# A change to a kernel

A Trainium2 kernel in raw Bass. Each change is traced through the code before it is run; then its result is given, and at the end why.

## The inputs

From the reference program:

~~~python
kernel_name = 'mk_early_fusion_d1_tok_img256_r4_07d63d'
~~~

The reference program's inputs, by name, type and shape:

~~~text
x: float32 [8, 1, 1024, 64]
txt: float32 [8, 512, 64]
L0_tok_d_gamma_batched: float32 [1024, 1024]
L0_tok_Wq: float32 [64, 64]
L0_tok_bq: float32 [64]
L0_tok_Wk: float32 [64, 64]
L0_tok_bk: float32 [64]
L0_tok_Wv: float32 [64, 64]
L0_tok_bv: float32 [64]
L0_tok_Wo: float32 [64, 64]
L0_tok_bo: float32 [64]
L0_tok_prelu_a: float32 []
L0_attn_fw_norm: float32 [64]
L0_attn_fw_in_proj: float32 [256, 64]
L0_attn_fw_conv_w: float32 [128, 4]
L0_attn_fw_conv_b: float32 [128]
L0_attn_fw_x_proj: float32 [36, 128]
L0_attn_fw_dt_w: float32 [128, 4]
L0_attn_fw_dt_b: float32 [128]
L0_attn_fw_A_log: float32 [128, 16]
L0_attn_fw_D: float32 [128]
L0_attn_fw_out_proj: float32 [64, 128]
L0_attn_bw_norm: float32 [64]
L0_attn_bw_in_proj: float32 [256, 64]
L0_attn_bw_conv_w: float32 [128, 4]
L0_attn_bw_conv_b: float32 [128]
L0_attn_bw_x_proj: float32 [36, 128]
L0_attn_bw_dt_w: float32 [128, 4]
L0_attn_bw_dt_b: float32 [128]
L0_attn_bw_A_log: float32 [128, 16]
L0_attn_bw_D: float32 [128]
L0_attn_bw_out_proj: float32 [64, 128]
L0_ffn_attention_mask: float32 [8, 1, 1, 1024]
L0_ffn_wr: float32 [64, 1]
L0_ffn_br: float32 [1]
L0_ffn_w1: float32 [64, 256]
L0_ffn_b1: float32 [256]
L0_ffn_w2: float32 [256, 64]
L0_ffn_b2: float32 [64]
~~~

## The kernel

This version passes the check below. Parts that the changes do not touch are left out, as marked.

~~~python
from contextlib import ExitStack
import concourse.bass as bass
import concourse.mybir as mybir
from concourse.alu_op_type import AluOpType as ALU
F32 = mybir.dt.float32
BF16 = mybir.dt.bfloat16
ACT = mybir.ActivationFunctionType
AX_X = mybir.AxisListType.X
P = 128
NB = 8
DM = 64
TI = 1024
TX = 512
L = TI + TX
NT = L // P
NI = TI // P
DI = 128
NS = 16
RK = 4
CH = 512
NC = L // CH
# ... lines 22 to 25 left out
KK = L // 2 - 1
EPS = 1e-5
HEAD, TAIL, PROJ = list(range(5)), list(range(5, 20)), [20]
ACT_HEAD = ["x0", "x0u", "x1", "x1u", "q0", "k0", "q1", "k1", "v", "r0", "r1"]
ACT_TAIL = [f"X{i}{h}" for i in range(3) for h in "lu"] + [f"s{i}" for i in range(12)]
# ... lines 31 to 38 stand in the diff
        return
    eng.wait_ge(sem, value)
def uses(where):
    return {"first": HEAD + PROJ, "mid": HEAD + TAIL + PROJ, "after": TAIL}[where]
def where_is(b):
    return {0: "first", NB: "after"}.get(b, "mid") if isinstance(b, int) else "mid"
def g_index(b, k):
    w = where_is(b)
    before = 0 if w == "first" else len(uses("first")) + len(uses("mid")) * (b - 1)
    return before + uses(w).index(k)
# ... lines 49 to 55 left out
def build(nc, T, out):
    with ExitStack() as ctx:
        def sb(name, shape, dt=F32):
            return ctx.enter_context(nc.sbuf_tensor(name, shape, dt))
        def sem(name):
            return ctx.enter_context(nc.semaphore(name))
        psum = ctx.enter_context(nc.psum_tensor("psum", [P, 8, 512], F32))
        bank = [psum[:, i, :] for i in range(8)]
        conv_dram = nc.dram_tensor("conv_scratch", (NB, 2, DI, L), F32, kind="Internal").ap()
        gate_dram = nc.dram_tensor("gate_scratch", (NB, 2, DI, L), F32, kind="Internal").ap()
        resid = sb("resid", [P, NB, NT, DM])
        ident = sb("ident", [P, P])
# ... lines 68 to 71 left out
        ones_row = sb("ones_row", [1, P])
# ... lines 73 to 77 left out
        a_neg = sb("a_neg", [DI, 2, NS])
        vecs = sb("vecs", [P, 2, 8])
        CB, DTB, DSK, NRM, CW = range(5)
# ... lines 81 to 88 stand in the diff
        ones_b = sb("ones_b", [P, P], BF16)
        rings = sb("rings", [P, 12, L])
        decay, drive, h, c_all = (rings[:, 2 * i:2 * i + 2, :] for i in range(4))
        y_part = rings[:, 8:12, :]
        xc_in = sb("xc_in", [P, 2, L])
        zs_in = sb("zs_in", [P, L])
        delta = sb("delta", [P, 2, L])
        du = sb("du", [P, 2, L])
        soft = sb("soft", [P, L])
        parts = sb("parts", [96, 2, L], BF16)
# ... lines 99 to 101 left out
        y_skip = sb("y_skip", [P, L])
        flat = rings[:, :, :].rearrange("p r t -> p (r t)")
        def carve(ap, start, *dims):
            size = 1
            for n in dims:
                size *= n
            part = ap[:, start:start + size]
            if len(dims) == 2:
                part = part.rearrange("p (a b) -> p a b", a=dims[0])
            return part, start + size
        gamma_t, at_ = carve(flat, 0, NI, TI)
        x_t, at_ = carve(flat, at_, TI)
        q_t, at_ = carve(flat, at_, TI)
        k_t, at_ = carve(flat, at_, TI)
        q_t, k_t = q_t[0:DM, :], k_t[0:DM, :]
        v_sb, at_ = carve(flat, at_, NI, DM)
        mixed, at_ = carve(flat, at_, 4, 512)
        r_t, at_ = carve(flat, at_, TI)
        x_in, at_ = carve(flat, at_, NI, DM)
        staged, at_ = carve(flat, at_, 4, 512)
        gamma_in, _ = carve(xc_in[:, :, :].rearrange("p r t -> p (r t)"), 0, 2, TI)
        du_flat = du[:, :, :].rearrange("p r t -> p (r t)")
        x_mid, at_ = carve(du_flat, 0, NT, DM)
        x_sq, at_ = carve(du_flat, at_, NT, DM)
        x_rms = du_flat[:, at_:at_ + NT * 2 * DM].rearrange("p (t a d) -> p t a d", t=NT, a=2)
        x_pair = delta[:, :, :].rearrange("p r t -> p (r t)")[:, 0:L + 8]
        zero_b = sb("zero_b", [P, NT], BF16)
        stat = sb("stat", [P, 10, NT])
# ... lines 130 to 133 left out
        dt_w = sb("dt_w", [DI, 2, RK])
        dtw_t = sb("dtw_t", [RK, 2, DI])
        op_w = sb("op_w", [DM, 2, DI])
# ... lines 137 to 153 stand in the diff
        prep_v = sem("prep_vector")
        prep_a = sem("prep_scalar")
        prep_p = sem("prep_tensor")
        prep_e = sem("prep_exp")
        masks = sem("masks_ready")
# ... lines 159 to 168 left out
        sq_root = sem("square_root")
# ... lines 170 to 195 left out
        part_done = sem("c_product")
        summed = sem("state_summed")
        skip_done = sem("skip_added")
# ... lines 199 to 215 stand in the diff
                return resid[:, b, :, :]
            return resid[:, bass.ds(b, 1), :, :].rearrange("p o t d -> p (o t) d")
        def dram_batch(ap, b):
# ... lines 219 to 221 left out
        def dram_b3(ap, b):
            if isinstance(b, int):
                return ap[b]
            return ap[bass.ds(b, 1)].rearrange("o t d -> (o t) d")
        def end_phase(eng, n):
            eng.sem_inc(phase_end, 1)
            eng.wait_ge(phase_end, 5 * n)
        G = bank[5:8]
        RT = bank[4]
        def wait_bank(eng, b, k):
# ... lines 232 to 235 left out
            elif w == "first":
# ... lines 237 to 240 left out
                j = [i for i in uses(ww) if i % 3 == k % 3][-1]
            if j == PROJ[0]:
                at_least(eng, prelu_done, bb + 1)
# ... lines 244 to 250 stand in the diff
            return b + (d + step) // 2, (d + step) % 2
        def state_before(b, d, n, back):
            m = n - back
            return (*at(b, d, m // NS), m % NS)
        @block.sync
        def _(sp):
            jobs = [
                (w_qk[0:DM, 0:DM], T["L0_tok_Wq"]), (w_qk[0:DM, DM:2 * DM], T["L0_tok_Wk"]),
                (w_qk[DM:DM + 1, 0:DM], T["L0_tok_bq"].rearrange("(a d) -> a d", a=1)),
                (w_qk[DM:DM + 1, DM:2 * DM], T["L0_tok_bk"].rearrange("(a d) -> a d", a=1)),
                (w_v[0:DM, :], T["L0_tok_Wv"]),
                (w_v[DM:DM + 1, :], T["L0_tok_bv"].rearrange("(a d) -> a d", a=1)),
                (w_o[0:DM, :], T["L0_tok_Wo"]),
                (w_o[DM:DM + 1, :], T["L0_tok_bo"].rearrange("(a d) -> a d", a=1)),
                (slope_in[:, :], T["L0_tok_prelu_a"]),
# ... lines 266 to 273 stand in the diff
            for d, pre in enumerate(PRE):
                def t(name):
                    return T[f"L0_attn_{pre}_{name}"]
# ... lines 277 to 291 left out
            for dst, src in jobs:
                sp.dma_start(dst, src).then_inc(wl, 16)
            assert len(jobs) == WEIGHTS
            for t in range(NI):
                if t >= 2:
                    sp.wait_ge(gamma_turned, 2 * (t - 1))
                sp.dma_start(gamma_in[:, t % 2, :], T["L0_tok_d_gamma_batched"][t * P:(t + 1) * P, :])\
                    .then_inc(gamma_ld[t % 2], 16)
            def x_load(b):
                src = T["x"][b, 0] if isinstance(b, int) else \
                    T["x"][bass.ds(b, 1)].rearrange("o a t d -> (o a t) d")
                if not (isinstance(b, int) and b == 0):
                    sp.wait_ge(g_full, g_index(b - 1, 1) + 1)
                sp.dma_start(x_in, src.rearrange("(t p) d -> p t d", p=P)).then_inc(x_loaded, 16)
            def stores(b):
                for q in range(12):
                    d, c, z = q // 6, (q % 6) // 2, q % 2
                    sp.wait_ge(act_read, act_value(b + 1, f"s{q}"))
                    dst = dram_batch(gate_dram if z else conv_dram, b)[d, :, c * CH:(c + 1) * CH]
                    sp.dma_start(dst, staged[:, q % 4, :]).then_inc(stored[q % 4], 16)
# ... lines 312 to 320 left out
            for s in stored:
                sp.wait_ge(s, 16 * 3 * NB)
            end_phase(sp, 1)
            def xc_load(b, d):
                at_least(sp, skip_done, NC * (nth(b, d) - 1))
                sp.dma_start(xc_in[:, d, :], dram_batch(conv_dram, b)[d]).then_inc(xc_ld[d], 16)
            def zs_load(b, d):
                at_least(sp, gated, nth(b, d))
                sp.dma_start(zs_in[:, :], dram_batch(gate_dram, b)[d]).then_inc(zs_ld, 16)
# ... lines 330 to 334 left out
            with sp.Fori(1, NB - 1) as b:
                for d in range(2):
                    zs_load(b, d)
                    xc_load(b + 1, d)
# ... lines 339 to 350 stand in the diff
            g.memset(ident[:, :], 0.0).then_inc(s_id, 1)
            pool.wait_ge(s_id, 1)
            g.affine_select(out=ident[:, :], in_=ident[:, :], compare_op=ALU.not_equal, fill=1.0,
                            base=0, pattern=[[-1, P]], channel_multiplier=1).then_inc(s_id, 1)
            for b in range(NB):
                pool.dma_start(resid[:, b, NI:NT, :], T["txt"][b].rearrange("(t p) d -> p t d", p=P))\
                    .then_inc(txt_loaded, 16)
            g.memset(ones_row[:, :], 1.0).then_inc(const, 1)
            g.memset(x_pair[:, :], 0.0)
            g.memset(ones_b[:, :], 1.0)
            g.memset(zero_b[:, :], 0.0)
            g.memset(pick[:, :, :], 0.0)
            g.memset(before[:, :], 1.0).then_inc(const, 1)
            pool.wait_ge(const, 2)
            g.affine_select(out=before[:, :], in_=before[:, :], compare_op=ALU.is_gt, fill=0.0,
# ... lines 366 to 373 left out
            def split(b, d, c):
# ... lines 375 to 377 left out
                g.tensor_tensor(high[:, slot, :], rest[:, slot, :], part_mask[:, 1:2].to_broadcast([96, CH]),
                                ALU.mult).then_inc(part2, 1)
# ... lines 380 to 384 left out
            def gate(b, d):
# ... lines 386 to 388 left out
                g.tensor_tensor(y_skip[:, :], y_skip[:, :], zs_in[:, :], ALU.mult).then_inc(gated, 1)
            def c_product(b, d, n):
# ... lines 391 to 393 left out
                at_least(pool, summed, NC * (i - 3))
                g.tensor_tensor(y_part[:, n % 4, :], h[:, n % 2, :], c_all[:, n % 2, :], ALU.mult)\
                    .then_inc(part_done, 1)
            def direction(b, d, back=True, ahead=True):
                for n in range(NS):
# ... lines 399 to 401 left out
                    if n == GATE_AT and back:
# ... lines 403 to 405 left out
            direction(0, 0, back=False)
            direction(0, 1)
            with pool.Fori(1, NB - 1) as b:
                for d in range(2):
                    direction(b, d)
            direction(NB - 1, 0)
            direction(NB - 1, 1, ahead=False)
# ... lines 413 to 418 stand in the diff
            act.wait_ge(wl, 16 * WEIGHTS)
            act.wait_ge(masks, 2)
            a.activation(a_neg[:, :, :], a_log[:, :, :], ACT.Exp).then_inc(prep_e, 1)
            act.wait_ge(const, 1)
            def tiles_of(ap, i, odd):
                return ap[0:DM, i * 512:(i + 1) * 512].rearrange("p (t o q) -> p t o q", o=2, q=P)[:, :, odd, :]
            def paired(ps, odd):
                return ps[DM * odd:DM * (odd + 1), 0:2 * P].rearrange("p (t q) -> p t q", q=P)
            def item(i, dst, src, scale=None):
                act.wait_ge(prep_p, i + 1)
                if scale is None:
                    return a.activation(dst, src, ACT.Copy)
                return a.activation(dst, src, ACT.Copy, scale=scale)
            for d in range(2):
                i = 7 * d
                bk = [bank[4 + (i + e) % 4] for e in range(7)]
# ... lines 435 to 437 left out
                for part in range(3):
                    last = item(i + 3, bc_rep[:, d, 32 * part:32 * (part + 1)], bk[3][:, RK:RK + 2 * NS])
                last.then_inc(prep_a, 1)
# ... lines 441 to 443 left out
            item(14, slope[:, :], bank[4 + 14 % 4][:, 0:1]).then_inc(prep_a, 1)
            for t in range(NI):
                act.wait_ge(gamma_turned, 2 * t + 1)
                a.activation(gamma_t[:, 0:4, t * P:(t + 1) * P],
                             bank[2 * t % 4][:, :].rearrange("p (s t) -> p s t", s=4), ACT.Copy)\
                    .then_inc(gamma_a, 1)
            def head(b):
                for k in range(2):
                    act.wait_ge(g_full, g_index(b, k) + 1)
                    for odd in range(2):
                        a.activation(tiles_of(x_t, k, odd), paired(G[k % 3], odd), ACT.Copy)\
                            .then_inc(act_read, 1)
                for k in range(2, 4):
                    c = k - 2
                    act.wait_ge(g_full, g_index(b, k) + 1)
                    a.activation(q_t[:, c * 512:(c + 1) * 512], G[k % 3][0:DM, :], ACT.Copy)\
                        .then_inc(act_read, 1)
                    a.activation(k_t[:, c * 512:(c + 1) * 512], G[k % 3][DM:P, :], ACT.Copy)\
                        .then_inc(act_read, 1)
                act.wait_ge(g_full, g_index(b, 4) + 1)
                a.activation(v_sb, G[4 % 3][:, :].rearrange("p (t d) -> p t d", t=NI), ACT.Copy)\
# ... lines 465 to 473 stand in the diff
                    a.activation(r_t[0:DM, h * 512:(h + 1) * 512], RT[0:DM, :], ACT.Copy)\
                        .then_inc(act_read, 1)
            def tail(b, prev):
                for i in range(3):
                    k = 5 + i
                    act.wait_ge(g_full, g_index(b, k) + 1)
                    a.activation(x_pair[0:DM, 3 + i * 512:3 + (i + 1) * 512], G[k % 3][0:DM, :], ACT.Copy)\
                        .then_inc(act_read, 1)
                    a.activation(x_pair[DM:P, 2 + i * 512:2 + (i + 1) * 512], G[k % 3][DM:P, :], ACT.Copy)\
                        .then_inc(act_read, 1)
                for q in range(12):
                    k, d = 8 + q, q // 6
                    act.wait_ge(g_full, g_index(b, k) + 1)
                    at_least(act, stored[q % 4], 16 * (3 * prev + q // 4))
                    bias = 0.0 if q % 2 else vecs[:, d, CB:CB + 1]
                    a.activation(staged[:, q % 4, :], G[k % 3][:, :], ACT.Silu, bias=bias)\
# ... lines 490 to 505 left out
            def raw_abs(b, d, c):
# ... lines 507 to 509 left out
                a.activation(soft[:, c * CH:(c + 1) * CH], bank[7][:, :], ACT.Abs,
                             bias=vecs[:, d, DTB:DTB + 1]).then_inc(abs_done, 1)
            def raw_relu(b, d, c):
                a.activation(delta[:, d, c * CH:(c + 1) * CH], bank[7][:, :], ACT.Relu,
                             bias=vecs[:, d, DTB:DTB + 1]).then_inc(relu_done, 1)
# ... lines 515 to 534 left out
            def direction(b, d, ahead=True):
                for n in range(NS):
# ... lines 537 to 541 left out
                    for c in range(NC):
# ... lines 543 to 545 left out
                        a.activation(c_all[:, n % 2, c * CH:(c + 1) * CH], bank[2 + (NC * n + c) % 2][:, :],
                                     ACT.Copy).then_inc(c_copied, 1)
# ... lines 548 to 570 left out
            with act.Fori(1, NB - 1) as b:
                for d in range(2):
                    direction(b, d)
            direction(NB - 1, 0)
# ... lines 575 to 597 stand in the diff
            def mm(o, lhsT, rhs, start=True, stop=True, **kw):
                return t_.matmul(o, lhsT, rhs, start=start, stop=stop, **kw)
            pe.wait_ge(s_id, 2)
            pe.wait_ge(wl, 16 * WEIGHTS)
            pe.wait_ge(const, 1)
            for d in range(2):
                i = 7 * d
                bk = [bank[4 + (i + e) % 4] for e in range(7)]
                def ready(e, i=i):
                    at_least(pe, prep_a, i + e - 3)
                pe.wait_ge(prep_v, 4 * d + 4)
                for p in range(2):
                    ready(p)
                    t_.transpose(bk[p][:, 0:P], tap_w[:, d, 2 * p:2 * p + 2, :].rearrange("p k i -> p (k i)"),
                                 ident[:, :]).then_inc(prep_p, 1)
                ready(2)
                t_.transpose(bk[2][0:DM, 0:P], in_w[:, d, 1, :], ident[:, :]).then_inc(prep_p, 1)
                ready(3)
                nx = RK + 2 * NS
                t_.transpose(bk[3][:, 0:nx], xp_w[:, d, :], ident[0:nx, 0:nx]).then_inc(prep_p, 1)
                ready(4)
                t_.transpose(bk[4][0:RK, 0:P], dt_w[:, d, :], ident[:, :]).then_inc(prep_p, 1)
                pe.wait_ge(prep_a, i + 5)
                mm(bk[5][:, 0:P], xp_w[0:RK, d, :], dtw_t[:, d, :]).then_inc(prep_p, 1)
                ready(6)
                t_.transpose(bk[6][:, 0:DM], op_w[:, d, :], ident[0:DM, 0:DM]).then_inc(prep_p, 1)
            at_least(pe, prep_a, 14 - 3)
            mm(bank[4 + 14 % 4][:, 0:1], ones_row[:, :], slope_in[:, :]).then_inc(prep_p, 1)
            for t in range(NI):
                pe.wait_ge(gamma_ld[t % 2], 16 * (t // 2 + 1))
                for h in range(2):
                    if t >= 2:
                        pe.wait_ge((gamma_a, gamma_v)[h], t - 1)
                    for s in range(4):
                        last = t_.transpose(bank[(2 * t + h) % 4][:, s * P:(s + 1) * P],
                                            gamma_in[:, t % 2, (4 * h + s) * P:(4 * h + s + 1) * P],
                                            ident[:, :])
                    last.then_inc(gamma_turned, 1)
            pe.wait_ge(prep_a, PREP)
            pe.wait_ge(const, 6)
            pe.wait_ge(masks, 2)
            pe.wait_ge(gamma_a, NI)
            pe.wait_ge(gamma_v, NI)
            def head(b):
                pe.wait_ge(x_loaded, 16 * (b + 1))
                for k in range(2):
                    wait_bank(pe, b, k)
                    for i in range(2):
                        t = 4 * k + 2 * i
                        last = t_.transpose(G[k % 3][:, i * P:(i + 1) * P],
                                            x_in[:, t:t + 2, :].rearrange("p t d -> p (t d)"), ident[:, :])
                    last.then_inc(g_full, 1)
                for k in range(2, 4):
# ... lines 651 to 653 left out
                    mm(G[k % 3][:, :], w_qk[:, :], x_t[0:DM + 1, c * 512:(c + 1) * 512]).then_inc(g_full, 1)
                wait_bank(pe, b, 4)
                for i in range(NI):
                    last = mm(G[4 % 3][:, i * DM:(i + 1) * DM], x_t[0:DM + 1, i * P:(i + 1) * P], w_v[:, :])
                last.then_inc(g_full, 1)
# ... lines 659 to 677 left out
            def tail(b, prev):
                pe.wait_ge(ln, LN_OPS * prev + 15)
                for i in range(3):
                    k = 5 + i
                    wait_bank(pe, b, k)
                    for q in range(4):
                        last = t_.transpose(G[k % 3][:, q * P:(q + 1) * P],
                                            x_rms[:, 4 * i + q, :, :].rearrange("p a d -> p (a d)"), ident[:, :])
                    last.then_inc(g_full, 1)
                pe.wait_ge(act_read, act_value(b, "X2u"))
                for q in range(12):
                    k, d, c, z = 8 + q, q // 6, (q % 6) // 2, q % 2
                    wait_bank(pe, b, k)
                    if z:
                        last = mm(G[k % 3][:, :], gate_t[:, d, :], x_pair[0:DM, c * 512 + 3:c * 512 + 515])
                    else:
                        o = c * 512 + (0 if d == 0 else 3)
                        mm(G[k % 3][:, :], conv_t[:, d, 0, :], x_pair[:, o:o + 512], stop=False)
                        last = mm(G[k % 3][:, :], conv_t[:, d, 1, :], x_pair[:, o + 2:o + 514], start=False)
                    last.then_inc(g_full, 1)
            def proj(b):
# ... lines 699 to 701 left out
                for i in range(NI):
                    last = mm(G[k % 3][:, i * DM:(i + 1) * DM], r_t[0:DM + 1, i * P:(i + 1) * P], w_o[:, :])
                last.then_inc(g_full, 1)
# ... lines 705 to 719 left out
            def delta_mm(b, d, c):
# ... lines 721 to 726 left out
                mm(bank[7][:, :], delta_t[:, d, :], xc_in[:, d, c * CH:(c + 1) * CH]).then_inc(raw_full, 1)
            def rep_mm(b, d, c):
# ... lines 729 to 733 left out
                mm(bank[7][0:96, :], bc_rep[:, d, :], xc_in[:, d, c * CH:(c + 1) * CH]).then_inc(rep_full, 1)
            def out_mm(b, d, part):
# ... lines 736 to 741 left out
                for t in range(8 * part, min(8 * part + 8, NT)):
                    last = mm(bank[7][:, t % 8 * DM:(t % 8 + 1) * DM], y_skip[:, t * P:(t + 1) * P], out_t[:, d, :])
                last.then_inc(out_full, 1)
            def spread_b(b, d, j):
# ... lines 746 to 750 left out
                mm(bank[j % 2][:, :], pick[:, n, :], parts[:, d, c * CH:(c + 1) * CH]).then_inc(b_full, 1)
            def spread_c(b, d, j):
# ... lines 753 to 755 left out
                mm(bank[2 + j % 2][:, :], pick[:, NS + n, :], parts[:, d, c * CH:(c + 1) * CH]).then_inc(c_full, 1)
# ... lines 757 to 787 left out
            direction(0, 0, back=False)
            direction(0, 1)
            with pe.Fori(1, NB - 1) as b:
# ... lines 791 to 793 left out
            direction(NB - 1, 1, ahead=False)
            direction(NB, 0, ahead=False, scans=False)
            for part in range(2):
# ... lines 797 to 834 stand in the diff
            v.memset(x_t[DM:DM + 1, :], 1.0)
            v.memset(r_t[DM:DM + 1, :], 1.0)
            v.memset(part_mask[0:96, 0:1], 1.0)
            v.memset(part_mask[0:96, 1:2], 0.0).then_inc(masks, 1)
            dve.wait_ge(masks, 1)
            v.memset(part_mask[0:32, 0:1], 0.0)
            v.memset(part_mask[64:96, 1:2], 1.0).then_inc(masks, 1)
            dve.wait_ge(wl, 16 * WEIGHTS)
            for d in range(2):
                for j in range(4):
                    tap = j if d == 0 else 3 - j
                    v.tensor_scalar(tap_w[:, d, j, :], in_w[:, d, 0, :], conv_w[:, d, tap:tap + 1], None,
                                    ALU.mult).then_inc(prep_v, 1)
            v.tensor_copy(w_rr[:, :], w_r[:, 0:1].to_broadcast([DM + 1, P])).then_inc(prep_v, 1)
            dve.wait_ge(prep_e, 1)
            v.tensor_scalar(a_neg[:, :, :], a_neg[:, :, :], -1.0, None, ALU.mult).then_inc(prep_v, 1)
            dve.wait_ge(prep_a, PREP)
            for t in range(NI):
                dve.wait_ge(gamma_turned, 2 * t + 2)
                v.tensor_copy(gamma_t[:, 4:8, t * P:(t + 1) * P],
                              bank[(2 * t + 1) % 4][:, :].rearrange("p (s t) -> p s t", s=4))\
# ... lines 856 to 858 left out
            def over(ap, n=DM):
                return ap.rearrange("p (t o) -> p t o", o=1).to_broadcast([P, NT, n])
            def prelu(b):
                dve.wait_ge(g_full, g_index(b, PROJ[0]) + 1)
                y = G[PROJ[0] % 3]
                v.tensor_scalar(neg_part[:, :], y[:, :], 0.0, slope[:, 0:1], ALU.min, ALU.mult).then_inc(neg_done, 1)
                dve.wait_ge(neg_done, b + 1)
                dst = tok(b)[:, 0:NI, :]
# ... lines 867 to 873 stand in the diff
                if i == -1:
                    dve.wait_ge(prelu_done, b + 1)
                else:
                    dve.wait_ge(ln, LN_OPS * b + i + 1)
                x = tok(b)
                if i == -1:
                    ins = v.tensor_scalar(x_mid, x, 1.0, None, ALU.mult)
                elif i == 0:
                    ins = v.tensor_reduce(st(S1), x_mid, AX_X, ALU.add)
                elif i == 1:
                    ins = v.tensor_scalar(st(MEAN), st(S1), 1.0 / DM, None, ALU.mult)
                elif i == 2:
                    ins = v.tensor_tensor(x_mid, x, over(st(MEAN)), ALU.subtract)
                elif i == 3:
                    ins = v.tensor_tensor(x_sq, x_mid, x_mid, ALU.mult)
                elif i == 4:
                    ins = v.tensor_reduce(st(S1), x_sq, AX_X, ALU.add)
                elif i == 5:
                    ins = v.tensor_scalar(st(VAR), st(S1), 1.0 / DM, None, ALU.mult)
                elif i == 6:
                    ins = v.tensor_scalar(st(VE), st(VAR), EPS, None, ALU.add)
                elif i == 7:
                    dve.wait_ge(sq_root, 2 * b + 1)
                    ins = v.reciprocal(st(RSTD), st(SD))
                elif i == 8:
                    ins = v.tensor_tensor(st(RR), st(RSTD), st(RSTD), ALU.mult)
                elif i == 9:
                    ins = v.tensor_tensor(st(RR), st(RR), st(VAR), ALU.mult)
                elif i == 10:
                    ins = v.tensor_scalar(st(ME), st(RR), EPS, None, ALU.add)
                elif i == 11:
                    dve.wait_ge(sq_root, 2 * b + 2)
                    ins = v.reciprocal(st(R2), st(SD2))
                elif i == 12:
                    ins = v.tensor_tensor(x_sq, x_mid, over(st(RSTD)), ALU.mult)
                elif i == 13:
                    for half in range(2):
                        ins = v.tensor_tensor(x_rms[:, :, half, :], x_sq, over(st(R2)), ALU.mult)
                else:
                    ins = v.scalar_tensor_tensor(x, x_sq, 2.0, x, ALU.mult, ALU.add)
                ins.then_inc(ln, 1)
            NORM_AT = {0: [-1, 0], 1: [1, 2], 2: [3], 3: [4], 4: [5, 6], 5: [7, 8, 9, 10], 7: [11, 12], 9: [13], 11: [14]}
            def mixer(b, prev=None):
                for j in range(2 * NI):
# ... lines 918 to 920 left out
                    v.tensor_tensor(mixed[:, j % 4, :], gamma_t[:, s, h * 512:(h + 1) * 512], bank[j % 4][:, :],
                                    ALU.mult).then_inc(mix_done, 1)
# ... lines 923 to 936 left out
            def finish_delta(b, d, c):
# ... lines 938 to 941 left out
                v.tensor_tensor(chunk, chunk, soft[:, c * CH:(c + 1) * CH], ALU.add).then_inc(delta_ready, 1)
            def delta_x(b, d, c):
                dve.wait_ge(delta_ready, NC * nth(b, d) + c + 1)
                dve.wait_ge(xc_ld[d], 16 * (b + 1))
                v.tensor_tensor(du[:, d, c * CH:(c + 1) * CH], delta[:, d, c * CH:(c + 1) * CH],
                                xc_in[:, d, c * CH:(c + 1) * CH], ALU.mult).then_inc(du_ready, 1)
            def less_first(b, d, c):
# ... lines 949 to 952 left out
                v.tensor_tensor(rest[:, slot, :], bank[7][0:96, :], high[:, slot, :], ALU.subtract).then_inc(rest_done, 1)
            def product(b, d, n, c):
# ... lines 955 to 958 left out
                v.tensor_tensor(drive[:, n % 2, c * CH:(c + 1) * CH], du[:, d, c * CH:(c + 1) * CH],
                                bank[j % 2][:, :], ALU.mult).then_inc(drive_done, 1)
            def scan(b, d, n):
# ... lines 962 to 965 left out
                step = 1 if d == 0 else -1
                v.tensor_tensor_scan(h[:, n % 2, ::step], decay[:, n % 2, ::step], drive[:, n % 2, ::step],
                                     0.0, ALU.mult, ALU.add).then_inc(scanned, 1)
# ... lines 969 to 975 left out
            def add_out(b, d, part):
                dve.wait_ge(out_full, 2 * nth(b, d) + part + 1)
                lo, up = 8 * part, min(8 * part + 8, NT)
# ... lines 979 to 1001 left out
            direction(0, 0, back=False)
            direction(0, 1)
            with dve.Fori(1, NB - 1) as b:
# ... lines 1005 to 1008 left out
            for c in range(NC):
                skip(NB - 1, 1, c)
            for part in range(2):
# ... lines 1012 to 1065 stand in the diff
    ("norm", "in_proj", "conv_w", "conv_b", "x_proj", "dt_w", "dt_b", "A_log", "D", "out_proj")] + [
    f"L0_ffn_{n}" for n in ("wr", "br", "w1", "b1", "w2", "b2")]
def kernel(**inputs):
# ... lines 1069 to 1079 left out
    out = nc.dram_tensor("out", (NB, L, DM), F32, kind="ExternalOutput").ap()
    build(nc, handles, out)
    return run_bass_kernel_spmd(nc, [arrays], core_ids=[0]).results[0]["out"]
~~~

## The check

Each version is built for the chip and then run in the instruction-level simulator with its race detector on. The run must end, and the outputs must be finite and agree with the reference within bounds. A version can fail by a data race, a semaphore race, a deadlock, NaN or inf, wrong values, a read of memory that it has not written, or a refusal by the build. The simulator fills memory that was never written with NaN and refuses most reads of bytes that still belong to an earlier tile. The race detector takes semaphore waits and drains, with what follows from them, as order. Queue order serves between TensorE's matmuls and transposes, except in the row-tile case below; on another engine it does not order a compute instruction's write after an earlier compute instruction's read, whatever the distance. It also counts as data races, when nothing orders them, two engines on one PSUM bank and 32-partition quadrant, reads included; two matmuls from different row tiles of one tiling mode into one bank and quadrant; and two Pool instructions in which different Q7 cores both read or both write the same 16 partitions, the cores being counted from each operand's start partition. A wait on an engine's compute instruction covers its earlier compute instructions. Most reads of SBUF or PSUM bytes last written under another tensor's name are refused, padding included.

## Change 1, to the kernel above

~~~diff
--- before.py
+++ after.py
@@ -31,8 +31,10 @@
 LAST_READ = {0: "x0u", 1: "x1u", 2: "k0", 3: "k1", 4: "v", **{5 + i: f"X{i}u" for i in range(3)},
              **{8 + i: f"s{i}" for i in range(12)}}
 LN_OPS = 16
-RANK_OPS = 4 * NT - 2
-P3_OPS = 11 + RANK_OPS + 5
+NORM3_OPS = 8
+FINAL_OPS = 6
+RING3 = 12
+TURNED = (0, 1, 4)
 PREP = 15
 def at_least(eng, sem, value):
     if isinstance(value, int) and value <= 0:
@@ -81,8 +83,8 @@
         pick = sb("pick", [96, 2 * NS, P], BF16)
         w_1 = sb("w_1", [DM, HID])
         b_1 = sb("b_1", [P, 2])
-        w_2 = sb("w_2", [P, 2, DM])
-        b_2 = sb("b_2", [1, DM])
+        w_2 = sb("w_2", [P, 2, 2 * DM])
+        b_2 = sb("b_2", [P, 1])
         w_r = sb("w_r", [DM + 1, 1])
         w_rr = sb("w_rr", [DM + 1, P])
         before = sb("before", [P, P])
@@ -137,17 +139,24 @@
         a_log = sb("a_log", [DI, 2, NS])
         conv_w = sb("conv_w", [P, 2, 4])
         slope_in = sb("slope_in", [1, 1])
-        xl, at_ = carve(flat, 0, NT, DM)
-        sq3, at_ = carve(flat, at_, NT, DM)
-        xl_t, at_ = carve(flat, at_, L)
-        w_row, at_ = carve(flat, at_, L)
-        w_diag, at_ = carve(flat, at_, L)
-        y_out, at_ = carve(flat, at_, NT, DM)
+        def two(ap, start=0):
+            return [carve(ap, start + i * NT * DM, NT, DM)[0] for i in range(2)]
+        x3 = two(flat, 0)
+        x_sum = two(flat, 2 * NT * DM)
+        sq3, at_ = carve(flat, 4 * NT * DM, NT, DM)
         higher = flat[:, at_:at_ + NT * L // 2].bitcast(BF16).rearrange("p (j t) -> p j t", j=NT)
+        xl = two(du_flat, 0)
+        y_out = two(du_flat, 2 * NT * DM)
+        w_row = [delta[:, i, :] for i in range(2)]
+        xl_t = soft
+        y_t = zs_in
         hid = xc_in
-        w_eq = sb("w_eq", [P, 2, P])
-        def higher_of(j):
-            return higher[:, j, :]
+        stat3 = sb("stat3", [P, 2, 6, NT])
+        row_sum = sb("row_sum", [P, 2, NT])
+        threshold = sb("threshold", [P, NT])
+        later = sb("later", [P, 1])
+        S1, MEAN, VE, SD, RSTD, VAR, RR, ME, SD2, R2 = range(10)
+        WT = VAR
         wl = sem("weights_loaded")
         s_id = sem("ident_ready")
         const = sem("constants_ready")
@@ -199,17 +208,23 @@
         gated = sem("gated")
         out_full = sem("out_full")
         added = sem("added")
-        v3 = sem("vector_step3")
+        n3 = sem("norm_step3")
+        sq_done = sem("squared3")
         root3 = sem("root3")
         t3 = sem("turned3")
         xt3 = sem("xl_turned_copied")
-        w3 = sem("router_full")
-        wc3 = sem("router_copied")
-        h3 = sem("hidden_full")
-        g3 = sem("gelu_done")
-        y3 = sem("ffn_full")
-        rk3 = sem("rank_full")
-        o3 = sem("out_stored")
+        m3 = sem("ring_full3")
+        r3 = sem("ring_read3")
+        wt3 = sem("weights_turned3")
+        wc3 = sem("weights_column3")
+        cmp3 = sem("compared3")
+        rk3 = sem("ranks_full3")
+        y3 = sem("ffn_turned3")
+        f3 = sem("final_step3")
+        sum3 = sem("residual_sum3")
+        out3 = sem("out_ready3")
+        thr3 = sem("threshold_step3")
+        o3 = [sem(f"out_stored{i}") for i in range(2)]
         block = ctx.enter_context(nc.Block())
         def tok(b):
             if isinstance(b, int):
@@ -244,7 +259,7 @@
             else:
                 at_least(eng, act_read, act_value(bb, LAST_READ[j]))
         PRE = ("fw", "bw")
-        WEIGHTS = 38
+        WEIGHTS = 40
         def nth(b, d):
             return 2 * b + d
         def at(b, d, step):
@@ -266,8 +281,10 @@
                 (w_1[:, :], T["L0_ffn_w1"]),
                 (b_1[:, 0:1], T["L0_ffn_b1"][0:P].rearrange("(p a) -> p a", a=1)),
                 (b_1[:, 1:2], T["L0_ffn_b1"][P:HID].rearrange("(p a) -> p a", a=1)),
-                (w_2[:, :, :], T["L0_ffn_w2"].rearrange("(g p) d -> p g d", p=P)),
-                (b_2[:, :], T["L0_ffn_b2"].rearrange("(a d) -> a d", a=1)),
+                (w_2[:, :, 0:DM], T["L0_ffn_w2"].rearrange("(g p) d -> p g d", p=P)),
+                (w_2[:, :, DM:P], T["L0_ffn_w2"].rearrange("(g p) d -> p g d", p=P)),
+                (b_2[0:DM, :], T["L0_ffn_b2"].rearrange("(p a) -> p a", a=1)),
+                (b_2[DM:P, :], T["L0_ffn_b2"].rearrange("(p a) -> p a", a=1)),
                 (w_r[0:DM, :], T["L0_ffn_wr"]),
                 (w_r[DM:DM + 1, :], T["L0_ffn_br"].rearrange("(a d) -> a d", a=1)),
             ]
@@ -339,12 +356,15 @@
             for d in range(2):
                 zs_load(NB - 1, d)
             end_phase(sp, 2)
-            sp.sem_inc(o3, 1)
-            with sp.Fori(0, NB) as b:
-                sp.wait_ge(v3, P3_OPS * b + P3_OPS)
-                sp.dma_start(dram_b3(out, b).rearrange("(t p) d -> p t d", p=P), y_out)\
-                    .then_inc(o3, 16)
-            sp.wait_ge(o3, 16 * NB + 1)
+            def store(p, u):
+                sp.wait_ge(out3, 2 * p + u + 1)
+                sp.dma_start(dram_b3(out, 2 * p + u).rearrange("(t p) d -> p t d", p=P), y_out[u])\
+                    .then_inc(o3[u], 16)
+            with sp.Fori(0, NB // 2) as p:
+                for u in range(2):
+                    store(p, u)
+            for u in range(2):
+                sp.wait_ge(o3[u], 16 * NB // 2)
         @block.gpsimd
         def _(pool):
             g = nc.gpsimd
@@ -413,6 +433,31 @@
             gate(NB - 1, 1)
             pool.wait_ge(gated, 2 * NB)
             end_phase(pool, 2)
+            def squares(p, u):
+                b = 2 * p + u
+                pool.wait_ge(n3, NORM3_OPS * b + 4)
+                g.tensor_tensor(sq3, xl[u], xl[u], ALU.mult).then_inc(sq_done, 1)
+            def residual_sum(p, u):
+                b = 2 * p + u
+                pool.wait_ge(n3, NORM3_OPS * (b + 1))
+                g.tensor_tensor(x_sum[u], x3[u], xl[u], ALU.add).then_inc(sum3, 1)
+            def output(p, u):
+                b = 2 * p + u
+                pool.wait_ge(f3, FINAL_OPS * (b + 1))
+                pool.wait_ge(sum3, b + 1)
+                g.tensor_tensor(y_out[u], y_out[u], x_sum[u], ALU.add).then_inc(out3, 1)
+            def pair(p, last=False):
+                for u in range(2):
+                    if not (last and u):
+                        squares(p + u, 1 - u)
+                        residual_sum(p + u, 1 - u)
+                    output(p, u)
+            squares(0, 0)
+            residual_sum(0, 0)
+            pair(0)
+            with pool.Fori(1, NB // 2 - 1) as p:
+                pair(p)
+            pair(NB // 2 - 1, last=True)
         @block.scalar
         def _(act):
             a = nc.scalar
@@ -465,9 +510,9 @@
                     .then_inc(act_read, 1)
             def roots(b):
                 act.wait_ge(ln, LN_OPS * b + 8)
-                a.activation(stat[:, 4, :], stat[:, 3, :], ACT.Sqrt).then_inc(sq_root, 1)
+                a.activation(stat[:, SD, :], stat[:, VE, :], ACT.Sqrt).then_inc(sq_root, 1)
                 act.wait_ge(ln, LN_OPS * b + 12)
-                a.activation(stat[:, 8, :], stat[:, 7, :], ACT.Sqrt).then_inc(sq_root, 1)
+                a.activation(stat[:, SD2, :], stat[:, ME, :], ACT.Sqrt).then_inc(sq_root, 1)
             def retained(b):
                 for h in range(2):
                     act.wait_ge(ret_mm, 2 * NI * b + NI * (h + 1))
@@ -575,23 +620,47 @@
             direction(NB - 1, 1, ahead=False)
             act.wait_ge(c_copied, PS * 2 * NB)
             end_phase(act, 2)
-            with act.Fori(0, NB) as b:
-                act.wait_ge(v3, P3_OPS * b + 7)
-                a.activation(stat[:, 4, :], stat[:, 3, :], ACT.Sqrt).then_inc(root3, 1)
+            def front(p, u):
+                b = 2 * p + u
+                act.wait_ge(n3, NORM3_OPS * b + 6)
+                a.activation(stat3[:, u, SD, :], stat3[:, u, VE, :], ACT.Sqrt).then_inc(root3, 1)
                 for i in range(3):
                     act.wait_ge(t3, 3 * b + i + 1)
                     for odd in range(2):
-                        a.activation(tiles_of(xl_t, i, odd), paired(bank[i], odd), ACT.Copy)\
-                            .then_inc(xt3, 1)
-                for i in range(3):
-                    act.wait_ge(w3, 3 * b + i + 1)
-                    a.activation(w_row[:, i * 512:(i + 1) * 512], bank[3 + i][:, :], ACT.Copy)\
-                        .then_inc(wc3, 1)
-                for i in range(6):
-                    hg, c = i // 3, i % 3
-                    act.wait_ge(h3, 6 * b + i + 1)
-                    a.activation(hid[:, hg, c * 512:(c + 1) * 512], bank[6 + i % 2][:, :],
-                                 ACT.Gelu_apprx_tanh, bias=b_1[:, hg:hg + 1]).then_inc(g3, 1)
+                        a.activation(tiles_of(xl_t, i, odd), paired(bank[TURNED[i]], odd), ACT.Copy).then_inc(xt3, 1)
+                for k in range(9):
+                    act.wait_ge(m3, RING3 * b + k + 1)
+                    if k < 3:
+                        if k == 0:
+                            at_least(act, cmp3, NT * (b - 1))
+                        a.activation(w_row[u][:, k * 512:(k + 1) * 512], bank[2 + k % 3][:, :], ACT.Copy)\
+                            .then_inc(r3, 1)
+                    else:
+                        c, hg = divmod(k - 3, 2)
+                        a.activation(hid[:, hg, c * 512:(c + 1) * 512], bank[2 + k % 3][:, :],
+                                     ACT.Gelu_apprx_tanh, bias=b_1[:, hg:hg + 1]).then_inc(r3, 1)
+            def back(p, u):
+                b = 2 * p + u
+                for k in range(9, RING3):
+                    c = k - 9
+                    act.wait_ge(m3, RING3 * b + k + 1)
+                    for odd in range(2):
+                        rows = slice(DM * odd, DM * (odd + 1))
+                        last = a.activation(
+                            y_t[rows, c * 256:(c + 1) * 256].rearrange("p (t q) -> p t q", q=P),
+                            bank[2 + k % 3][rows, :].rearrange("p (t o q) -> p t o q", o=2, q=P)[:, :, odd, :],
+                            ACT.Identity, bias=b_2[rows, 0:1])
+                    last.then_inc(r3, 1)
+            def pair(p, last=False):
+                for u in range(1 if last else 2):
+                    front(p + u, 1 - u)
+                    back(p + u, 1 - u)
+            front(0, 0)
+            back(0, 0)
+            pair(0)
+            with act.Fori(1, NB // 2 - 1) as p:
+                pair(p)
+            pair(NB // 2 - 1, last=True)
         @block.tensor
         def _(pe):
             t_ = nc.tensor
@@ -797,38 +866,69 @@
                 out_mm(NB - 1, 1, part)
             pe.wait_ge(out_full, 2 * 2 * NB)
             end_phase(pe, 2)
-            pe.wait_ge(masks, 3)
-            with pe.Fori(0, NB) as b:
-                pe.wait_ge(v3, P3_OPS * b + 9)
+            def front(p, u):
+                b = 2 * p + u
+                pe.wait_ge(n3, NORM3_OPS * (b + 1))
+                at_least(pe, wc3, b)
+                at_least(pe, r3, RING3 * b)
                 for i in range(3):
                     for q in range(2):
                         t = 4 * i + 2 * q
-                        last = t_.transpose(bank[i][:, q * P:(q + 1) * P],
-                                            xl[:, t:t + 2, :].rearrange("p t d -> p (t d)"), ident[:, :])
+                        last = t_.transpose(bank[TURNED[i]][:, q * P:(q + 1) * P],
+                                            xl[u][:, t:t + 2, :].rearrange("p t d -> p (t d)"), ident[:, :])
                     last.then_inc(t3, 1)
                 for i in range(3):
                     pe.wait_ge(xt3, 6 * b + 2 * i + 2)
-                    mm(bank[3 + i][:, :], w_rr[:, :], xl_t[0:DM + 1, i * 512:(i + 1) * 512]).then_inc(w3, 1)
-                for i in range(6):
-                    hg, c = i // 3, i % 3
-                    if i >= 2:
-                        pe.wait_ge(g3, 6 * b + i - 1)
-                    mm(bank[6 + i % 2][:, :], w_1[:, hg * P:(hg + 1) * P], xl_t[0:DM, c * 512:(c + 1) * 512])\
-                        .then_inc(h3, 1)
-                pe.wait_ge(g3, 6 * b + 6)
-                for t in range(NT):
-                    o = bank[t // 8][:, (t % 8) * DM:(t % 8 + 1) * DM]
-                    mm(o, ones_row[:, :], b_2[:, :], stop=False)
-                    mm(o, hid[:, 0, t * P:(t + 1) * P], w_2[:, 0, :], start=False, stop=False)
-                    last = mm(o, hid[:, 1, t * P:(t + 1) * P], w_2[:, 1, :], start=False)
-                last.then_inc(y3, 1)
-                mm(bank[2][:, 0:NT], ones_b[:, :], zero_b[:, :], stop=False, skip_group_check=True)
+                    at_least(pe, r3, RING3 * b + i - 2)
+                    mm(bank[2 + i][:, :], w_rr[:, :], xl_t[0:DM + 1, i * 512:(i + 1) * 512]).then_inc(m3, 1)
+                for k in range(3, 9):
+                    c, hg = divmod(k - 3, 2)
+                    pe.wait_ge(r3, RING3 * b + k - 2)
+                    mm(bank[2 + k % 3][:, :], w_1[:, hg * P:(hg + 1) * P], xl_t[0:DM, c * 512:(c + 1) * 512])\
+                        .then_inc(m3, 1)
+                    if k == 5:
+                        for t in range(NT):
+                            last = t_.transpose(bank[1][:, 256 + t:256 + t + P], w_row[u][:, t * P:(t + 1) * P],
+                                                ident[:, :])
+                        last.then_inc(wt3, 1)
+            def ranks(p, u):
+                b = 2 * p + u
+                at_least(pe, f3, FINAL_OPS * (b - 1) + 3)
+                mm(bank[5][:, 0:NT], ones_b[:, :], zero_b[:, :], stop=False, skip_group_check=True)
                 for j in range(NT):
-                    pe.wait_ge(v3, P3_OPS * b + 11 + (0 if j == 0 else 4 * j - 1) + (3 if j in (0, NT - 1) else 4))
-                    for t in range(NT):
-                        last = mm(bank[2][:, t:t + 1], higher_of(j)[:, t * P:(t + 1) * P], ones_b[:, 0:1],
+                    pe.wait_ge(cmp3, NT * b + j + 1)
+                    for t in range(j, NT):
+                        last = mm(bank[5][:, t:t + 1], higher[:, j, :][:, t * P:(t + 1) * P], ones_b[:, 0:1],
                                   start=False, stop=j == NT - 1, skip_group_check=True)
                 last.then_inc(rk3, 1)
+            def back(p, u):
+                b = 2 * p + u
+                for k in range(9, RING3):
+                    c, o = k - 9, bank[2 + k % 3][:, :]
+                    pe.wait_ge(r3, RING3 * b + k - 2)
+                    mm(o, w_2[:, 0, :], hid[:, 0, c * 512:(c + 1) * 512], stop=False)
+                    mm(o, w_2[:, 1, :], hid[:, 1, c * 512:(c + 1) * 512], start=False).then_inc(m3, 1)
+                at_least(pe, f3, FINAL_OPS * b)
+                for t in range(0, NT, 2):
+                    if t % 4 == 0:
+                        pe.wait_ge(r3, RING3 * b + 10 + t // 4)
+                    last = t_.transpose(bank[6 + t // 8][:, t % 8 * DM:(t % 8 + 2) * DM],
+                                        y_t[:, t * DM:(t + 2) * DM], ident[:, :])
+                last.then_inc(y3, 1)
+            def pair(p, last=False):
+                for u in range(2):
+                    if not (last and u):
+                        front(p + u, 1 - u)
+                    ranks(p, u)
+                    if not (last and u):
+                        back(p + u, 1 - u)
+            pe.wait_ge(masks, 3)
+            front(0, 0)
+            back(0, 0)
+            pair(0)
+            with pe.Fori(1, NB // 2 - 1) as p:
+                pair(p)
+            pair(NB // 2 - 1, last=True)
         @block.vector
         def _(dve):
             v = nc.vector
@@ -867,7 +967,6 @@
                 v.scalar_tensor_tensor(dst, y[:, :].rearrange("p (t d) -> p t d", t=NI), 0.0,
                                        neg_part[:, :].rearrange("p (t d) -> p t d", t=NI), ALU.max, ALU.add)\
                     .then_inc(prelu_done, 1)
-            S1, MEAN, VAR, VE, SD, RSTD, RR, ME, SD2, R2 = range(10)
             def st(i):
                 return stat[:, i, :]
             def norm_step(b, i):
@@ -1012,54 +1111,86 @@
                 add_out(NB - 1, 1, part)
             dve.wait_ge(added, 2 * 2 * NB)
             end_phase(dve, 2)
+            v.memset(row_sum[:, :, :], 0.0)
             v.memset(xl_t[DM:DM + 1, :], 1.0).then_inc(masks, 1)
-            with dve.Fori(0, NB) as b:
-                step = [0]
-                def then(ins, hold=True):
-                    step[0] += 1
-                    ins.then_inc(v3, 1)
-                    if hold:
-                        dve.wait_ge(v3, P3_OPS * b + step[0])
-                x = tok(b)
-                then(v.tensor_scalar(xl, x, 1.0, None, ALU.mult))
-                then(v.tensor_reduce(st(S1), xl, AX_X, ALU.add))
-                then(v.tensor_scalar(st(MEAN), st(S1), 1.0 / DM, None, ALU.mult))
-                then(v.tensor_tensor(xl, x, over(st(MEAN)), ALU.subtract))
-                then(v.tensor_tensor(sq3, xl, xl, ALU.mult))
-                then(v.tensor_reduce(st(S1), sq3, AX_X, ALU.add))
-                then(v.tensor_scalar(st(VE), st(S1), 1.0 / DM, EPS, ALU.mult, ALU.add))
-                dve.wait_ge(root3, b + 1)
-                then(v.reciprocal(st(RSTD), st(SD)))
-                then(v.tensor_tensor(xl, xl, over(st(RSTD)), ALU.mult))
-                dve.wait_ge(wc3, 3 * b + 3)
-                then(v.tensor_tensor(w_diag.rearrange("p (t q) -> p t q", t=NT),
-                                     w_row.rearrange("p (t q) -> p t q", t=NT),
-                                     ident[:, :].rearrange("p (o q) -> p o q", o=1).to_broadcast([P, NT, P]),
-                                     ALU.mult))
-                then(v.tensor_reduce(st(MEAN), w_diag.rearrange("p (t q) -> p t q", t=NT), AX_X, ALU.add))
-                for j in range(NT):
-                    hi, w = higher_of(j), stat[:, MEAN, j:j + 1]
-                    lo, up = j * P, (j + 1) * P
-                    if j:
-                        then(v.tensor_scalar(hi[:, 0:lo], w_row[:, 0:lo], w, None, ALU.is_lt), False)
-                    if j < NT - 1:
-                        then(v.tensor_scalar(hi[:, up:L], w_row[:, up:L], w, None, ALU.is_le), False)
-                    then(v.scalar_tensor_tensor(w_eq[:, j % 2, :], w_row[:, lo:up], w, before[:, :],
-                                                ALU.is_equal, ALU.mult))
-                    then(v.scalar_tensor_tensor(hi[:, lo:up], w_row[:, lo:up], w, w_eq[:, j % 2, :],
-                                                ALU.is_lt, ALU.add), False)
+            v.tensor_reduce(later[:, :], before[:, :], AX_X, ALU.add).then_inc(thr3, 1)
+            dve.wait_ge(thr3, 1)
+            for j in range(NT):
+                v.tensor_scalar(threshold[:, j:j + 1], later[:, :], -1.0, float(KK - (NT - 1 - j) * P),
+                                ALU.mult, ALU.add).then_inc(thr3, 1)
+            dve.wait_ge(thr3, 1 + NT)
+            def norm3(p, u, i):
+                b = 2 * p + u
+                at_least(dve, n3, NORM3_OPS * b + i)
+                def s3(k):
+                    return stat3[:, u, k, :]
+                if i == 0:
+                    at_least(dve, sum3, b - 1)
+                    ins = v.tensor_scalar(x3[u], tok(b), 1.0, None, ALU.mult)
+                elif i == 1:
+                    ins = v.tensor_reduce(s3(S1), x3[u], AX_X, ALU.add)
+                elif i == 2:
+                    ins = v.tensor_scalar(s3(MEAN), s3(S1), 1.0 / DM, None, ALU.mult)
+                elif i == 3:
+                    ins = v.tensor_tensor(xl[u], x3[u], over(s3(MEAN)), ALU.subtract)
+                elif i == 4:
+                    dve.wait_ge(sq_done, b + 1)
+                    ins = v.tensor_reduce(s3(S1), sq3, AX_X, ALU.add)
+                elif i == 5:
+                    ins = v.tensor_scalar(s3(VE), s3(S1), 1.0 / DM, EPS, ALU.mult, ALU.add)
+                elif i == 6:
+                    dve.wait_ge(root3, b + 1)
+                    ins = v.reciprocal(s3(RSTD), s3(SD))
+                else:
+                    ins = v.tensor_tensor(xl[u], xl[u], over(s3(RSTD)), ALU.mult)
+                ins.then_inc(n3, 1)
+            def compare(p, u, j):
+                w, row, hi = stat3[:, u, WT, j:j + 1], w_row[u], higher[:, j, :]
+                lo, up = j * P, (j + 1) * P
+                ins = v.scalar_tensor_tensor(hi[:, lo:up], row[:, lo:up], w, before[:, :], ALU.is_le, ALU.mult,
+                                             accum_out=row_sum[:, 0, j:j + 1])
+                if j < NT - 1:
+                    ins = v.tensor_scalar(hi[:, up:L], row[:, up:L], w, 0.0, ALU.is_le, ALU.add,
+                                          accum_out=row_sum[:, 1, j:j + 1])
+                ins.then_inc(cmp3, 1)
+            def final(p, u):
+                b = 2 * p + u
+                q, w = stat3[:, u, S1, :], stat3[:, u, WT, :]
+                def then(k, ins):
+                    ins.then_inc(f3, 1)
+                    if k < 4:
+                        dve.wait_ge(f3, FINAL_OPS * b + k + 1)
+                dve.wait_ge(cmp3, NT * (b + 1))
+                then(0, v.tensor_tensor(q, row_sum[:, 0, :], threshold[:, :], ALU.add))
+                then(1, v.tensor_tensor(q, q, row_sum[:, 1, :], ALU.add))
                 dve.wait_ge(rk3, b + 1)
-                then(v.scalar_tensor_tensor(st(R2), bank[2][:, 0:NT], float(KK), st(MEAN), ALU.is_lt, ALU.mult))
+                then(2, v.tensor_tensor(q, bank[5][:, 0:NT], q, ALU.is_lt))
+                then(3, v.tensor_tensor(q, q, w, ALU.mult))
                 dve.wait_ge(y3, b + 1)
-                dve.wait_ge(o3, 16 * b + 1)
-                for lo, up in ((0, 8), (8, NT)):
-                    then(v.tensor_tensor(y_out[:, lo:up, :],
-                                         bank[lo // 8][:, 0:(up - lo) * DM].rearrange("p (t d) -> p t d", d=DM),
-                                         stat[:, R2, lo:up].rearrange("p (t o) -> p t o", o=1)
-                                         .to_broadcast([P, up - lo, DM]), ALU.mult))
-                then(v.tensor_tensor(y_out, y_out, xl, ALU.add))
-                then(v.tensor_tensor(y_out, y_out, x, ALU.add))
-                assert step[0] == P3_OPS
+                at_least(dve, o3[u], 16 * p)
+                for k, (lo, up) in enumerate(((0, 8), (8, NT))):
+                    then(4 + k, v.tensor_tensor(
+                        y_out[u][:, lo:up, :],
+                        bank[6 + k][:, 0:(up - lo) * DM].rearrange("p (t d) -> p t d", d=DM),
+                        q[:, lo:up].rearrange("p (t o) -> p t o", o=1).to_broadcast([P, up - lo, DM]), ALU.mult))
+            NORM3_AT = {0: [0], 1: [1], 2: [2, 3], 5: [4], 6: [5], 7: [6], 8: [7]}
+            def pair(p, last=False):
+                for u in range(2):
+                    b = 2 * p + u
+                    dve.wait_ge(wt3, b + 1)
+                    v.tensor_copy(stat3[:, u, WT, :], bank[1][:, 256:256 + NT]).then_inc(wc3, 1)
+                    dve.wait_ge(wc3, b + 1)
+                    for j in range(NT):
+                        compare(p, u, j)
+                        for i in NORM3_AT.get(j, []) if not (last and u) else []:
+                            norm3(p + u, 1 - u, i)
+                    final(p, u)
+            for i in range(NORM3_OPS):
+                norm3(0, 0, i)
+            pair(0)
+            with dve.Fori(1, NB // 2 - 1) as p:
+                pair(p)
+            pair(NB // 2 - 1, last=True)
 INPUTS = ["x", "txt", "L0_tok_d_gamma_batched"] + [f"L0_tok_{n}" for n in
     ("Wq", "bq", "Wk", "bk", "Wv", "bv", "Wo", "bo", "prelu_a")] + [
     f"L0_attn_{d}_{n}" for d in ("fw", "bw") for n in
~~~

### Trace

1. Hunks in order.
- Constants: `NORM3_OPS` 8, `FINAL_OPS` 6, `RING3` 12, `TURNED` banks 0, 1, 4.
- `w_2` becomes [128,2,128], `b_2` [128,1].
- Phase-3 views: `x3`, `x_sum`, `sq3`, `higher` in `rings`; `xl`, `y_out` in `du`; `w_row` in `delta`; `xl_t`=`soft`; `y_t`=`zs_in`. New `stat3`, `row_sum`, `threshold`, `later`; `w_eq` removed; stat indices renumbered.
- Phase-3 semaphores replaced, `o3` split in two.
- `WEIGHTS` 40, with two more jobs.
- SP stores in pairs.
- Pool gains `squares`, `residual_sum`, `output`.
- `roots` uses names.
- ACT `front`/`back`; PE `front`/`ranks`/`back`.
- Old index line removed; DVE `norm3`, `compare`, `final`.

2. Space and counts. `du_flat` holds 3072 elements, four views of 768 fill it exactly. `flat` uses 3840+9216=13056 of 18432. `stat3` has 6 rows; the largest index used is `WT`=5. New allocations roughly cancel the removed `w_eq`. Jobs go from 38 to 40, as asserted. `roots` read (4,3),(8,7) as SD,VE,SD2,ME and now names the same roles. Whether omitted lines index `stat` by number is not visible.

3. Batch order. `(p + u, 1 - u)` gives b = 2p+u+1. PE: front0, back0, front1, ranks0, back1, …, front7, ranks6, back7, ranks7. ACT: front/back 0 to 7. Pool: sq0, rs0, sq1, rs1, out0, sq2, rs2, out1, …, out6, out7. DVE: norm0, then for each b copy, compares interleaved with norm(b+1), final(b). Inside `Fori(1, 3)` every `at_least` value is positive.

4. A cycle? DVE loop b waits `root3` b+2. ACT reaches that Sqrt after back(b), which needs `m3` up to 12b+12; PE issues those matmuls before its `f3` wait. PE front(b+1) needs `n3` 8(b+2) and `wc3` b+1, both raised in DVE loop b before `final(b)`. `final(b)` needs `rk3` b+1 from ranks(b) and `y3` b+1 from back(b), which waits `f3` 6b from final(b-1). Pool sq(b+1) precedes out(b) and needs only `n3` 8(b+1)+4. Last trip: out7 needs `f3` 48; SP ends on `16 * NB // 2` = 64, four stores per semaphore. Every chain points backward.

5. Ring banks 2 to 4. Item k uses bank 2+k%3; PE waits `r3` 12b+k-2, the read of item k-3. Bank 4 is also `TURNED[2]`: `at_least(pe, r3, RING3 * b)` covers item 11 of b-1, and the router matmul i=2 waits `xt3` 6b+6, after ACT's copies. In `back`, chunks 0, 1, 2 need Gelu counts 12b+5, +7, +9 and wait +7, +8, +9: chunk 2 is met exactly.

6. Bank 1 has three users. ACT's reads end at `xt3` 6b+4, which PE awaits before the `k == 5` transposes; these also follow `r3` 12b+3, so `w_row[u]` is complete. Columns run to 256+11+128=395. Writes overlap; the Trainium skill, "PSUM — Partial Sum Buffer", states that matmuls start and complete in program order, so column 256+t keeps tile t. DVE copies after `wt3` b+1; the next `front` waits `wc3` before rewriting the bank, and ACT's next read follows `t3`. No two engines overlap.

7. Banks 5 to 7. ranks(b) waits `f3` 6(b-1)+3, the `is_lt` read of bank 5: 3 for b=1, 39 for b=7. Only the zero matmul starts the group. Transposes into 6 and 7 wait `f3` 6b; DVE reads them after `y3`. `y_t` chunk t//4 is awaited by `r3` 12b+10+t//4. ACT rewrites `y_t`, `hid`, `xl_t` only after `m3` or `t3` counts later than PE's reads, and a wait covers earlier instructions.

8. Single `higher` and `row_sum`. compare(b+1) follows `dve.wait_ge(rk3, b + 1)` and the held `f3` steps 0 and 1. ranks reads only t ≥ j, exactly what `compare` writes. `row_sum[:, 1, 11]` keeps the memset zero, ordered by the `thr3` wait. `w_row[u]` is rewritten after `cmp3` 12(b-1), the end of compare(b-2).

9. Unheld steps 4 and 5 of `final` read `q` = `stat3[:, u, S1]`. Is the next write ordered? It is norm3(b+2, 1), which follows `dve.wait_ge(wc3, ...)` on a copy issued after those steps. That wait covers them. `WT` was last read at held step 3.

10. `x_sum` on Pool. out0 reads `x_sum[0]`; rs2 writes it two instructions later, and queue order does not count. rs2 waits `n3` 24. Step 4 of norm 2 waits `sq_done` 3, raised by sq2, issued after out0, so out0 is covered. In general rs(b+2) ← `n3` ← `sq_done` b+3 ← out(b); for rs7 it is `sq_done` 8 after out5. All Pool operands are SBUF from partition 0.

11. Other double buffers. `x3[u]` waits `sum3` b-1, the read by rs(b-2). `xl[u]` is rewritten after that wait and after `wt3` b, later than PE's transposes of b-2; step 7 follows `sq_done`. `sq3` is rewritten after `n3` 8b+4, past the previous reduce. `y_out[u]` waits `o3[u]` 16p, and the next store follows through `f3` and `out3`, so each semaphore has one DMA in flight.

12. First reads. Each view lies inside one named tensor. `soft` row 64 gets ones before `masks` 3; rows 0:64 are copied for all 12 tiles. `y_t` columns 0:768 are written in both partition halves. Both halves of `w_2` and `b_2` are loaded. DVE instructions take at most one PSUM input.

13. Values. Old rank of token s: tokens with larger weight, ties counted where earlier. New column sum: earlier tokens with w_s ≤ w_i. Later tokens with larger weight number N − rows, N = `later` + (11−j)·128. col + N − rows < 767 equals col < `threshold` + rows, which is what `final` forms. This holds for a strictly triangular `before`; its `affine_select` is partly left out. The FFN pairs map row half o, pair t to columns (2t+o)·64 after transposing, matching the old layout. The output remains ffn·q + x + xl. Whether `accum_out` overwrites with a plain row sum in these two forms, the Trainium skill does not say; the targets are fp32.

14. Weighing. No certain fault appears in the printed lines: waits close each reuse, counts meet, and the rank algebra is equivalent. The riskiest new access is the Pool write of `x_sum[u]` after `output`, closed by `dve.wait_ge(sq_done, b + 1)` carried through `pool.wait_ge(n3, NORM3_OPS * (b + 1))`. The open point is `accum_out` handling. The version should pass.

Verdict before the run: it passes the check (chance of passing: 77 in 100).

### Result

The version passed the check.

## Why change 1 passed

A near version failed with a data race:

~~~text
PsumBankConflict: PSUM bank conflict (core 0): Activation READ(psum) and the earlier PE WRITE(psum) both use PSUM bank 0, partitions 0-31, and nothing orders them: the earlier instruction is PE instruction #3347 and engine Activation is only synchronized with PE instructions through #3345.
Prior Instruction I-6306 :  PE Matmult out=[dt.float32@psum_set+384:[[4096, 128], [1, 128]]] in=[dt.float32@ident_set:[[128, 128], [1, 128]], dt.float32@du_set+384:[[3072, 128], [1, 128]]] start_tensor_calc=True stop_tensor_calc=True is_transpose=True tile_size=(128, 128) tile_position=(0, 0)  update:S[turned3]++1
[cut]
~~~

From that version to this one:

~~~diff
--- before.py
+++ after.py
@@ -35,4 +35,5 @@
 FINAL_OPS = 6
 RING3 = 12
+TURNED = (0, 1, 4)
 PREP = 15
 def at_least(eng, sem, value):
@@ -626,7 +627,6 @@
                 for i in range(3):
                     act.wait_ge(t3, 3 * b + i + 1)
-                    src = bank[i // 2][:, i % 2 * 256:(i % 2 + 1) * 256]
                     for odd in range(2):
-                        a.activation(tiles_of(xl_t, i, odd), paired(src, odd), ACT.Copy).then_inc(xt3, 1)
+                        a.activation(tiles_of(xl_t, i, odd), paired(bank[TURNED[i]], odd), ACT.Copy).then_inc(xt3, 1)
                 for k in range(9):
                     act.wait_ge(m3, RING3 * b + k + 1)
@@ -870,9 +870,10 @@
                 b = 2 * p + u
                 pe.wait_ge(n3, NORM3_OPS * (b + 1))
-                at_least(pe, xt3, 6 * b)
+                at_least(pe, wc3, b)
+                at_least(pe, r3, RING3 * b)
                 for i in range(3):
                     for q in range(2):
                         t = 4 * i + 2 * q
-                        last = t_.transpose(bank[i // 2][:, (i % 2 * 2 + q) * P:(i % 2 * 2 + q + 1) * P],
+                        last = t_.transpose(bank[TURNED[i]][:, q * P:(q + 1) * P],
                                             xl[u][:, t:t + 2, :].rearrange("p t d -> p (t d)"), ident[:, :])
                     last.then_inc(t3, 1)
@@ -887,5 +888,4 @@
                         .then_inc(m3, 1)
                     if k == 5:
-                        at_least(pe, wc3, b)
                         for t in range(NT):
                             last = t_.transpose(bank[1][:, 256 + t:256 + t + P], w_row[u][:, t * P:(t + 1) * P],
~~~

The most exposed place is the phase-3 hand-off of turned `xl` tiles from TensorE to ScalarE. TensorE issues all three groups without waiting between them, while ScalarE reads group i after `act.wait_ge(t3, 3 * b + i + 1)` alone. The deciding rule is the check's: two engines on one PSUM bank and quadrant race even on disjoint columns. The Trainium skill, "PSUM — Partial Sum Buffer", states the same for trn2.

The near version wrote `bank[i // 2]`, so groups 0 and 1 shared bank 0. The named transpose writes `psum_set+384` = (1·2+1)·128 from `du_set+384` = 6·64: i=1, q=1. ScalarE's read is the copy of group 0: it is synchronised only through #3345, two instructions before #3347, whereas the copy of group 1 waits for the `t3` count that #3347 itself raises.

`TURNED = (0, 1, 4)` gives each group its own bank. Both borrowed banks have other readers. `at_least(pe, wc3, b)`, moved to the top of `front`, keeps bank 1 clear of VectorE's copy of columns 256:268. `at_least(pe, r3, RING3 * b)` covers ScalarE's read of ring item 11, bank 2+11%3 = 4. It also covers ScalarE's earlier `xt3` copies, replacing `at_least(pe, xt3, 6 * b)`. No run shown here drops either wait alone. The simulator pass settles nothing about the chip.

The trace in hindsight. Steps 5 and 6 decided it, closing banks 4 and 1 with `r3` and `wc3`; no step stated that one bank per group is what separates ScalarE's reads from the next transposes. Step 5: "chunk 2 is met exactly" is right: chunks need both Gelu halves, counts 12b+5, +7, +9 (items 4, 6, 8), and wait for +7, +8, +9. Step 8: "the end of compare(b-2)" is right, 12(b-1). Step 2 rested on left-out `stat` lines and step 13 on the partly printed `before`. The result settles both, and the `accum_out` doubt, for the simulator only.

To carry over. When TensorE fills several groups back to back, without waiting between them, while another engine reads each after its own count, check that all these groups sit in different PSUM banks or quadrants, not merely different columns. For each borrowed bank, find the wait that covers its other readers.
